# A change to a kernel

A Trainium2 kernel in raw Bass. Each change is traced through the code before it is run; then its result is given, and at the end why.

## The inputs

From the reference program:

~~~python
kernel_name = 'mk_prb_d1_jaxref_r8_678f8f'
_drawn_inputs = setup_inputs
def setup_inputs(seed: int=0):
    np.random.seed(seed)
    _w = jnp.asarray
    def _L0_attn_setup():
        import jax, jax.numpy as jnp
        import numpy as np
        B, T, H = (4, 512, 256)
        G_EPS = 0.5
        LN_EPS = 1e-05
        INIT_STD = 0.02
        def _g_log(x):
            return jnp.where(x >= 0, jnp.log(jax.nn.relu(x) + G_EPS), -jax.nn.softplus(-x))
        key = jax.random.key(seed)
        ks = jax.random.split(key, 4)
        return {'hidden_states': jax.random.normal(ks[0], (B, T, H), jnp.float32), 'W_z': jax.random.normal(ks[1], (H, H), jnp.float32) * INIT_STD, 'b_z': jnp.zeros((H,), jnp.float32), 'W_h': jax.random.normal(ks[2], (H, H), jnp.float32) * INIT_STD, 'b_h': jnp.zeros((H,), jnp.float32), 'ln_w': jnp.ones((H,), jnp.float32), 'ln_b': jnp.zeros((H,), jnp.float32), 'h0': jax.random.normal(ks[3], (H,), jnp.float32) * INIT_STD}
    _L0_attn_in = _L0_attn_setup()
    def _L0_ffn_setup():
        import jax, jax.numpy as jnp
        import numpy as np
        NUM_EXPERTS = 8
        TOP_K = 2
        HIDDEN = 256
        FFN = 704
        BATCH, SEQ = (2, 128)
        key = jax.random.key(seed)
        ks = jax.random.split(key, 5)
        scale = 0.02
        hidden_states = jax.random.normal(ks[0], (BATCH, SEQ, HIDDEN), dtype=jnp.float32)
        w_gate = jax.random.normal(ks[1], (NUM_EXPERTS, HIDDEN), dtype=jnp.float32) * scale
        w1 = jax.random.normal(ks[2], (NUM_EXPERTS, FFN, HIDDEN), dtype=jnp.float32) * scale
        w2 = jax.random.normal(ks[3], (NUM_EXPERTS, HIDDEN, FFN), dtype=jnp.float32) * scale
        w3 = jax.random.normal(ks[4], (NUM_EXPERTS, FFN, HIDDEN), dtype=jnp.float32) * scale
        return {'hidden_states': hidden_states, 'w_gate': w_gate, 'w1': w1, 'w2': w2, 'w3': w3}
    _L0_ffn_in = _L0_ffn_setup()
    _d = {'L0_attn_hidden_states': _L0_attn_in['hidden_states'], 'L0_attn_W_z': _L0_attn_in['W_z'], 'L0_attn_b_z': _L0_attn_in['b_z'], 'L0_attn_W_h': _L0_attn_in['W_h'], 'L0_attn_b_h': _L0_attn_in['b_h'], 'L0_attn_ln_w': _L0_attn_in['ln_w'], 'L0_attn_ln_b': _L0_attn_in['ln_b'], 'L0_attn_h0': _L0_attn_in['h0'], 'L0_ffn_w_gate': _L0_ffn_in['w_gate'], 'L0_ffn_w1': _L0_ffn_in['w1'], 'L0_ffn_w2': _L0_ffn_in['w2'], 'L0_ffn_w3': _L0_ffn_in['w3']}
    _x0 = _d['L0_attn_hidden_states']
    _d['L0_attn_hidden_states'] = jax.random.normal(jax.random.fold_in(jax.random.key(seed), 1), (2, 1024, 256), dtype=_x0.dtype)
    del _x0
    return _d
def setup_inputs(seed=0):
    import zlib
    import numpy as np
    out = dict(_drawn_inputs(seed))
    spreads = {'L0_attn_b_z': (0.0, 1.18),
     'L0_attn_b_h': (0.0, 0.939),
     'L0_attn_ln_w': (1.0, 0.2),
     'L0_attn_ln_b': (0.0, 0.389)}
    factors = {'L0_attn_h0': 64.0,
     'L0_ffn_w_gate': 6.286,
     'L0_ffn_w1': 5.52,
     'L0_ffn_w2': 5.451,
     'L0_ffn_w3': 5.452,
     'L0_attn_W_h': 6.592}
    for name, (base, spread) in spreads.items():
        noise = np.random.default_rng([zlib.crc32(name.encode()), seed]).standard_normal(out[name].shape)
        drawn = base * np.exp(spread * noise) if base else spread * noise
        out[name] = jnp.asarray(drawn.astype(out[name].dtype))
    for name, factor in factors.items():
        out[name] = (out[name] * factor).astype(out[name].dtype)
    return out
~~~

## The kernel

This version passes the check below. Parts that the changes do not touch are left out, as marked.

~~~python
import concourse.bass as bass
from concourse import mybir
from contextlib import ExitStack
P = 128
B, T, D = 2, 1024, 256
NTOK = B * T
NT = NTOK // P
Q = D // P
E, F = 8, 704
NTILES = (2 * NTOK + E * (P - 1)) // P
ORDER = (0, 2, 1, 3)
AT = (0, 0, 1, 2)
DEEP = 4
NCOL = -(-NTILES // DEEP) * DEEP + DEEP
LOOP = 4
SURE = 2 * NTOK // P + 1
FULL = F // P
HC = FULL + 1
TAIL = F - FULL * P
W13 = Q * 2 * F
WMAIN = W13 + FULL * D
WALL = WMAIN + D
LOADS = 5 * 16
PARTS_OF_H = 4
PIECES = 4
WP = WALL // PIECES
SMALL = [("wg", Q * E), ("bias", 2 * Q), ("h0", Q), ("wzh", Q * 2 * D), ("ln", 2 * D)]
FIRST = Q * E + 3 * Q
CH = 512
NCH = NTOK // CH
LN_EPS = 1e-5
NSTAT = B * (T + 1) * D
XD = D + 2
PARTS = [(0, 256), (256, 512), (512, F)]
SPLIT = 512
WARM = 96
FILL = 8
LAST_FILL = 12
BIG = 3.0e38
def build_program(nc, x, small, w_main, w_tail, out, xn_dram):
    fp32, f32r, i32 = mybir.dt.float32, mybir.dt.float32r, mybir.dt.int32
    u32, bf16 = mybir.dt.uint32, mybir.dt.bfloat16
    ALU, ACT, AX = mybir.AluOpType, mybir.ActivationFunctionType, mybir.AxisListType
    ds = bass.ds
    ctx = ExitStack()
    with ctx:
        def sb(name, shape, dt=fp32):
            return ctx.enter_context(nc.sbuf_tensor(name, shape, dt))
        def sem(name):
            return ctx.enter_context(nc.semaphore(name))
# ... lines 51 to 54 left out
        M = xnT_M[:, :].rearrange("p (g t) -> p g t", g=4)
        U = sb("U", [P, 2 * NTOK])
        Ug = U[:, :].rearrange("p (g t) -> p g t", g=4)
        A = sb("A", [P, 2 * NTOK])
# ... lines 59 to 64 left out
        def grid(v):
            return v.rearrange("p (q n) -> p q n", q=Q)
        def chunk_of(v, c):
            return grid(v[:, :])[:, :, c * CH:(c + 1) * CH]
        nns = [grid(tmp[:, 2 + c, :]) for c in range(NCH)]
        l2s = [grid(tmp[:, c, :]) for c in range(2)] + nns[2:]
        g_h = tflat[:, 0:F]
# ... lines 72 to 76 left out
        xT = sb("xT", [P, 2, 2, D], f32r)
        onehot_tile = hT[:, :, :].rearrange("p a n -> p (a n)")[:, 0:2 * NT * NCOL]
        onehot_pos = xT[:, :, :, :].rearrange("p a b n -> p a (b n)")
        work = sb("work", [P, DEEP * (XD + D)])
# ... lines 81 to 93 left out
        nmean = sb("nmean", [P, NT])
        ident = sb("ident", [P, P])
        tri = sb("tri", [P, P])
        ones = sb("ones", [P, P])
# ... lines 98 to 104 left out
        w12 = sb("w12", [P, 2, NT])
        first_pick = sb("first_pick", [P, NCOL])
        wrow = sb("wrow", [P, NCOL + 1])
        slot_i = sb("slot_i", [P, 3, 2 * NT], i32)
        scol = sb("scol", [P, 1], u32)
        gidx = sb("gidx", [P, NCOL], u32)
        sidx = sb("sidx", [P, NCOL], u32)
        eid = sb("eid", [P, NCOL], i32)
        tiles = sb("tiles", [P, 1], i32)
        plan_col = sb("plan_col", [P, 2])
        tiles_whole = sb("tiles_whole", [P, 1], i32)
        plan = sb("plan", [P, NCOL + 1], i32)
        u0 = sb("u0", [P, 4])
        u0t = sb("u0t", [P, 6, Q])
        gst = sb("gst", [P, 8, 6])
        gs = sb("gs", [P, 16])
        st3 = sb("st3", [P, 2, 6])
        mv3 = sb("mv3", [P, 2, 2])
        std = sb("std", [P, NT])
        at = [0]
        def ut(cols):
            at[0] += cols
            return work[:, at[0] - cols:at[0]]
        logit = ut(NT * E)
        t_a, t_b, hot1, hot2, slots = (ut(NT * E) for _ in range(5))
        tot = ut(E * NT)
        cum = ut(E * NT)
        keep = ut(E * NT)
        m12 = ut(2 * NT)
        idx8 = ut(2 * NT)
        slot_f, pos_f, tile_f, id_f = (ut(2 * NT) for _ in range(4))
        cnt, one8 = (ut(E) for _ in range(2))
        thr = ut(E * NT)
        dtab, dpad, dtok = (ut(NCOL) for _ in range(3))
        pad_row = ut(NCOL)
        hflat = hst[:, :]
        ht_at = [0]
        def pt(cols):
            ht_at[0] += cols
            return hflat[:, ht_at[0] - cols:ht_at[0]]
        cmp8 = pt(NCOL * E)
        ntile, tend, tstart, last = (pt(E) for _ in range(4))
        when = pt(3 * (E - 1))
        plan_f, eid_f = pt(NCOL + 1), pt(NCOL)
        PS = ctx.enter_context(nc.psum_tensor("PS", [P, 8 * 512], fp32))
        up_wide = PS[:, 0:2 * 512].rearrange("p (n m c) -> p n m c", n=2, m=2)
        w1_ps = [up_wide[:, :, 0, :], PS[:, 2 * 512:2 * 512 + F - SPLIT]]
        w3_ps = [up_wide[:, :, 1, :], PS[:, 2 * 512 + F - SPLIT:2 * 512 + 2 * (F - SPLIT)]]
        sls = [sl[:, 0:SPLIT].rearrange("p (n c) -> p n c", n=2), sl[:, SPLIT:F]]
        g_hs = [g_h[:, 0:SPLIT].rearrange("p (n c) -> p n c", n=2), g_h[:, SPLIT:F]]
        hT_ps = PS[:, 3 * 512:3 * 512 + HC * P]
        xT_ps = PS[:, 5 * 512:5 * 512 + D].rearrange("p (q n) -> p q n", q=Q)
        y_ps = PS[:, 6 * 512:6 * 512 + D]
        stat_ps = PS[:, 7 * 512:7 * 512 + 4]
        tr_ps = PS[:, 7 * 512:8 * 512]
        cumh_ps = PS[:, 7 * 512:8 * 512]
        xT0_ps, xT1_ps = (PS[:, b * 512:b * 512 + D].rearrange("p (q n) -> p q n", q=Q) for b in (7, 6))
        k_ps = PS[:, 0:2 * CH]
        yh_ps = PS[:, 2 * CH:4 * CH]
        cum_ps = PS[:, 4 * CH:6 * CH]
        rank_ps = PS[:, 6 * 512:6 * 512 + NT * E]
        tot_ps = PS[:, 6 * 512 + 128:6 * 512 + 128 + NT * E]
        table_ps = PS[:, 6 * 512 + 256:6 * 512 + 256 + NCOL]
        plan_ps = PS[0:1, 7 * 512 + D:7 * 512 + D + 2 * NCOL]
        logit_ps = PS[:, 7 * 512:7 * 512 + NT * E]
        warm_ps = PS[:, 7 * 512 + 256:7 * 512 + 256 + P]
        s_x = [sem(f"x_loaded{g}") for g in range(8)]
        s_small = sem("small_inputs_loaded")
        s_large = sem("projections_loaded")
        s_raw = sem("expert_loaded")
        s_const = sem("constants_made")
        s_pool = sem("pool_steps")
        s_dve = sem("dve_steps")
        s_act = sem("act_steps")
        s_xn = sem("xn_tiles_by_pool_ready")
        s_xo = sem("xn_tiles_by_act_ready")
        s_xnd = sem("xn_stored")
        s_xtr = sem("xn_transposed")
        s_xnT = sem("xnT_ready")
        s_lg = sem("logits_done")
        s_mr = sem("group_scales_ready")
        s_pick = sem("picks_ready")
        s_rank = sem("ranks_done")
        s_pos = sem("onehots_ready")
        s_posu = sem("onehots_used")
        s_idx = sem("tables_ready")
        s_gix = sem("gather_table_ready")
        s_rw = sem("routing_weights_ready")
        s_ws = sem("row_weights_ready")
        s_wl = sem("last_row_weights_ready")
        s_fill = sem("x_copied_to_result")
        s_ab = sem("attention_added")
        s_col = sem("plan_columns_ready")
        s_row = sem("plan_rows_ready")
        s_eid = sem("tile_experts_ready")
        s_ctl = sem("tile_plan_ready")
        s_zin = sem("gap_ready")
        s_zex = sem("gap_exp_done")
        s_u0a = sem("u0_exp_done")
        s_u0b = sem("u0_logs_done")
        s_u0i = sem("u0_inputs_ready")
        s_nb = sem("minus_b_h_ready")
        s_kp = sem("k_projected")
        s_k = sem("k_and_h_projected")
        s_kb = sem("kb_ready")
        s_yr = sem("k_and_h_read")
        s_e = sem("act_chain")
        s_l1 = sem("l1_ready")
        s_l3 = sem("l3_ready")
        s_ex = sem("l2_exp_done")
        s_l2 = sem("l2_ready")
        s_c = sem("c_ready")
        s_cum = sem("cumsum_done")
        s_cumh = sem("half_cumsum_done")
        s_E = sem("cumsum_read")
        s_Eh = sem("half_cumsum_read")
        s_uc = [sem(f"u_chunk_steps{c}") for c in range(4)]
# ... lines 222 to 225 left out
        s_sc = sem("scatter_column_ready")
        s_xt = sem("x_tile_transposed")
        s_xhi = sem("x_hi_ready")
        s_xlo = sem("x_lo_ready")
        s_up = sem("up_done")
# ... lines 231 to 262 left out
        def hold(eng, s, value):
            eng.wait_ge(s, value)
            eng.nop(nofuse=True)
        def tail(eng, tile, end=None, drain=None):
            used = eng.value_load(tiles[0:1, 0:1], min_val=SURE, max_val=NTILES)
            def nest(j):
                with eng.If(used > j):
                    tile((j - 1) // LOOP, (j - 1) % LOOP)
                    if j + 1 < NTILES:
                        nest(j + 1)
                    if drain:
                        drain(j)
                    eng.nop(nofuse=True)
            nest(SURE)
            if end:
                end(used)
        def wslot(e, part, a):
            return wflat[:, ds(e % 2 * (2 * WALL) + (a + part * WALL), WP)]
# ... lines 281 to 299 left out
                def row(w, a, b):
                    return w[ds(e, 1)][:, :, a:b].rearrange("a p n -> (a p) n")
# ... lines 302 to 307 left out
        def _(pool):
            n = [0]
            def step(ins):
                n[0] += 1
                ins.then_inc(s_pool, 1)
                pool.wait_ge(s_pool, n[0])
            pool.memset(ident[:, :], 0.0).then_inc(s_const, 1)
            pool.memset(ones[:, :], 1.0).then_inc(s_const, 1)
            pool.memset(tri[:, :], 1.0).then_inc(s_const, 1)
# ... lines 317 to 319 left out
            pool.wait_ge(s_const, 6)
            pool.affine_select(out=ident[:, :], in_=ident[:, :], compare_op=ALU.not_equal, fill=1.0, base=0,
                               pattern=[[-1, P]], channel_multiplier=1).then_inc(s_const, 1)
            pool.affine_select(out=tri[:, :], in_=tri[:, :], compare_op=ALU.is_gt, fill=0.0, base=0,
# ... lines 324 to 326 left out
            pool.iota(iota_c[:, :], [[1, P]], base=0, channel_multiplier=0,
                      allow_small_or_imprecise_dtypes=True).then_inc(s_const, 1)
            pool.iota(id_f.rearrange("p (k t) -> p k t", k=2), [[NTOK, 2], [P, NT]], base=1, channel_multiplier=1,
                      allow_small_or_imprecise_dtypes=True).then_inc(s_const, 1)
            pool.iota(pad_row, [[0, NCOL]], base=NTOK + 1, channel_multiplier=1,
                      allow_small_or_imprecise_dtypes=True).then_inc(s_const, 1)
            pool.memset(eps[:, :], LN_EPS).then_inc(s_const, 1)
            pool.wait_ge(s_const, 13)
# ... lines 335 to 341 left out
            def gather(j):
                if j >= DEEP:
                    pool.wait_ge(s_xt, j - DEEP + 1)
                    pool.wait_ge(s_ws, j - DEEP + 1)
                k = j % DEEP
                pool.indirect_dma_start(xg[:, k, :], None, xn_dram,
                                        bass.IndirectOffsetOnAxis(gidx[:, j:j + 1], 0)).then_inc(s_gt[k], 16)
            def rows_added(j, parts):
                if j:
                    pool.wait_ge(s_st, 16 * j)
                if j == 0:
                    pool.wait_ge(s_fill, 16)
                if parts:
                    pool.wait_ge(s_ab, 16 * parts)
            def scatter(j, parts):
                rows_added(j, parts)
                pool.wait_ge(s_y, j + 2)
                pool.indirect_dma_start(out, bass.IndirectOffsetOnAxis(sidx[:, j:j + 1], 0),
                                        ysb[:, j % DEEP, :], None, compute_op=ALU.add).then_inc(s_st, 16)
            def add_attention(j, before, parts):
                pool.wait_ge(s_p2, 4 * parts)
                rows_added(j, before)
                for m in range(before, parts):
                    pool.dma_start(out[4 * m * P:4 * (m + 1) * P, :].rearrange("(t p) d -> p t d", p=P),
                                   xn[:, 4 * m:4 * m + 4, :], accum_op=ALU.add).then_inc(s_ab, 16)
            def split_due(before, j):
                done = pool.value_load(plan[0:1, ds(j + 1, 1)], min_val=0, max_val=PIECES * (E - 1))
                with pool.If(before < done):
                    with pool.Fori(before, done) as p:
                        part = pool.snap(p % PIECES * WP)
                        hold(pool, s_hi, p + (PIECES + 1))
                        lo, hi = (wslot(p // PIECES + 1, n, part) for n in (1, 0))
                        pool.tensor_tensor(lo, raw[:, ds(part, WP)], hi.bitcast(fp32), ALU.subtract).then_inc(s_w, 1)
                return done
# ... lines 376 to 400 left out
            def drain(j):
                if j + DEEP < NTILES:
                    pool.wait_ge(s_gt[j % DEEP], 16 * ((j + DEEP) // DEEP + 1))
# ... lines 404 to 417 left out
        def _(act):
# ... lines 419 to 427 left out
            def chain(ins):
                e_steps[0] += 1
                ins.then_inc(s_e, 1)
                act.wait_ge(s_e, e_steps[0])
            def deviations(g):
                act.wait_ge(s_var0, g + 1)
                act.activation(std[:, 4 * g:4 * g + 4], mv[:, 4 * g:4 * g + 4, 1], ACT.Sqrt,
                               bias=eps[:, :]).then_inc(s_std0, 1)
            def normal(g):
                act.wait_ge(s_mr, g + 1)
                t = 4 * g + 1
                act.activation(xn[:, t, :], xn[:, t, :], ACT.Identity, scale=rstd[:, t:t + 1],
                               bias=nmean[:, t:t + 1]).then_inc(s_xo, 1)
            def evacuate(m):
                act.wait_ge(s_xtr, m + 1)
                act.activation(xnT[:, :, 2 * P * m:2 * P * (m + 1)].rearrange("p q (t n) -> p t q n", t=2),
                               PS[:, (4 + m % 2) * 512:(5 + m % 2) * 512].rearrange("p (t q n) -> p t q n", t=2, q=Q),
                               ACT.Copy).then_inc(s_xnT, 1)
            def k_part(c):
                act.wait_ge(s_kp, c + 1)
                for q in range(Q):
                    act.activation(chunk_of(U, c)[:, q, :], k_ps[:, q * CH:(q + 1) * CH], ACT.Identity,
                                   bias=bias_sb[:, 0, q:q + 1]).then_inc(s_kb, 1)
            def k_log(c):
                l1 = chunk_of(A, c)
                act.wait_ge(s_kb, 2 * c + 2)
                chain(act.activation(l1, chunk_of(U, c), ACT.Abs))
                chain(act.activation(l1, l1, ACT.Exp, scale=-1.0))
                act.activation(l1, l1, ACT.Ln, bias=1.0).then_inc(s_l1, 1)
            def h_part(c):
                act.wait_ge(s_k, c + 1)
                for sign, dst, b in ((1.0, chunk_of(xnT_M, c), bias_sb[:, 1, :]), (-1.0, nns[c], nbias[:, :])):
                    for q in range(Q):
                        act.activation(dst[:, q, :], yh_ps[:, q * CH:(q + 1) * CH], ACT.Relu,
                                       scale=sign, bias=b[:, q:q + 1]).then_inc(s_yr, 1)
            def h_log(c):
                act.wait_ge(s_yr, 4 * c + 4)
                act.activation(chunk_of(xnT_M, c), chunk_of(xnT_M, c), ACT.Ln, scale=2.0, bias=1.0).then_inc(s_l3, 1)
            def h_exp(c):
                act.wait_ge(s_yr, 4 * c + 4)
                if c >= 2:
                    act.wait_ge(s_uc[c], 1)
                act.activation(l2s[c], nns[c], ACT.Exp, scale=-1.0).then_inc(s_ex, 1)
            def h_log1p(c):
                act.wait_ge(s_ex, c + 1)
                act.activation(l2s[c], l2s[c], ACT.Ln, bias=1.0).then_inc(s_l2, 1)
# ... lines 474 to 500 left out
            def x_hi(j, slot, src=xT_ps):
                act.wait_ge(s_xt, j + 1)
                act.activation(xT[:, slot, 0, :].rearrange("p (q n) -> p q n", q=Q), src, ACT.Copy).then_inc(s_xhi, 1)
            def row_weight(j):
                k = j % DEEP
                act.wait_ge(s_gt[k], 16 * (j // DEEP + 1))
                act.activation(wrow[:, j:j + 1], xg[:, k, D:D + 1], ACT.Identity, scale=first_pick[:, j:j + 1],
                               bias=xg[:, k, D + 1:D + 2]).then_inc(s_ws, 1)
# ... lines 509 to 524 left out
            def h_hi(j):
                act.wait_ge(s_ht, j + 1)
                act.wait_ge(s_dn, j + 0)
                act.activation(hT[:, 0, :], hT_ps, ACT.Copy).then_inc(s_hhi, 1)
            def silu(j):
                for n in range(2):
                    act.wait_ge(s_up, 2 * j + (n + 1))
                    act.activation(sls[n], w1_ps[n], ACT.Silu).then_inc(s_silu, 1)
            def split_due(before, j):
                done = act.value_load(plan[0:1, ds(j + 1, 1)], min_val=0, max_val=PIECES * (E - 1))
                with act.If(before < done):
                    with act.Fori(before, done) as p:
                        part = act.snap(p % PIECES * WP)
                        hold(act, s_raw, p // PIECES * LOADS + 2 * LOADS)
                        act.activation(wslot(p // PIECES + 1, 0, part), raw[:, ds(part, WP)], ACT.Copy).then_inc(s_hi, 1)
                return done
# ... lines 541 to 547 left out
            def y_copy(j):
                act.wait_ge(s_dn, j + 1)
                act.wait_ge(s_ws, j + 1)
                if j >= DEEP:
                    act.wait_ge(s_st, 16 * (j - DEEP + 1))
                act.activation(ysb[:, j % DEEP, :], y_ps, ACT.Copy, scale=wrow[:, j:j + 1]).then_inc(s_y, 1)
            def decay(r):
                act.wait_ge(s_D, r + 1)
                act.activation(Dg[:, r, :], Dg[:, r, :], ACT.Exp).then_inc(s_De, 1)
            def increment(r):
                g = ORDER[r]
                act.wait_ge(s_Em, r + 1)
                act.activation(Ug[:, g, :], Ug[:, g, :], ACT.Exp).then_inc(s_Ee, 1)
            def scan_log(r):
                g = ORDER[r]
                act.wait_ge(s_S, r + 1)
                act.activation(Ug[:, g, :], Ug[:, g, :], ACT.Ln).then_inc(s_lS, 1)
            def deviation():
                act.wait_ge(s_var, 1)
                act.activation(gs[:, 15:16], stat_ps[:, 2:3], ACT.Sqrt, scale=1.0 / (NSTAT - 1)).then_inc(s_std, 1)
            def normal_exp(r):
                g = ORDER[r]
                act.wait_ge(s_norm, 1)
                act.activation(Ag[:, g, :], Ag[:, g, :], ACT.Exp, scale=gs[:, 8:9], bias=gs[:, 9:10]).then_inc(s_hx, 1)
            def row_deviations(h):
                act.wait_ge(s_p1, 3 * (4 * h + 4))
                act.activation(std[:, 8 * h:8 * h + 8], mv[:, 8 * h:8 * h + 8, 1], ACT.Sqrt,
                               bias=eps[:, :]).then_inc(s_std3, 1)
# ... lines 576 to 605 left out
            def roots(j):
                if j == 18:
                    deviation()
                else:
                    row_deviations((j - 23) // 4)
# ... lines 611 to 639 left out
            def last_copy(used):
                hold(act, s_ws, used)
                act.activation(wrow[:, NCOL:NCOL + 1], wrow[:, ds(used - 1, 1)], ACT.Copy).then_inc(s_wl, 1)
                act.wait_ge(s_wl, 1)
                hold(act, s_dn, used)
                act.activation(hst[:, 0:D], y_ps, ACT.Copy, scale=wrow[:, NCOL:NCOL + 1]).then_inc(s_y, 1)
            tail(act, tile, last_copy)
        @block.vector
        def _(dve):
            n = [0]
            def step(ins):
                n[0] += 1
                ins.then_inc(s_dve, 1)
                dve.wait_ge(s_dve, n[0])
# ... lines 654 to 657 left out
            def scales(g):
                group = slice(4 * g, 4 * g + 4)
                dve.wait_ge(s_std0, g + 1)
                step(dve.reciprocal(rstd[:, group], std[:, group]))
                dve.scalar_tensor_tensor(nmean[:, group], mv[:, group, 0], -1.0, rstd[:, group], ALU.mult,
                                         ALU.mult).then_inc(s_mr, 1)
# ... lines 664 to 690 left out
            def te(v):
                return v.rearrange("p (t e) -> p t e", e=E)
            def over_e(v):
                return v.rearrange("p (t a) -> p t a", a=1).to_broadcast([P, NT, E])
# ... lines 695 to 718 left out
            step(dve.tensor_tensor_scan(cum, keep, tot, 0.0, ALU.mult, ALU.add))
            step(dve.tensor_copy(cnt, cum.rearrange(et, e=E)[:, :, NT - 1]))
            step(dve.tensor_scalar(eid_f[:, 0:NT], iota_c[:, 0:NT], float(P), None, ALU.mult))
            step(dve.tensor_tensor(thr.rearrange(et, e=E), cnt.rearrange("p (e a) -> p e a", a=1).to_broadcast([P, E, NT]),
                                   eid_f[:, 0:NT].rearrange("p (a t) -> p a t", a=1).to_broadcast([P, E, NT]), ALU.is_gt))
            step(dve.tensor_reduce(ntile, thr.rearrange(et, e=E), AX.X, ALU.add))
            step(dve.tensor_scalar(ntile, ntile, 1.0, None, ALU.max))
            step(dve.tensor_tensor_scan(tend, one8, ntile, 0.0, ALU.mult, ALU.add))
            step(dve.tensor_tensor(tstart, tend, ntile, ALU.subtract))
            step(dve.tensor_tensor(cum, cum, tot, ALU.subtract))
            step(dve.scalar_tensor_tensor(cum.rearrange(et, e=E), tstart.rearrange("p (e a) -> p e a", a=1)
                                          .to_broadcast([P, E, NT]), float(P), cum.rearrange(et, e=E), ALU.mult, ALU.add))
            step(dve.tensor_tensor(te(slots), cum.rearrange("p (e t) -> p t e", e=E), te(rank_ps), ALU.add))
            for k, hot in ((0, hot1), (1, hot2)):
                step(dve.tensor_tensor(t_a, hot, slots, ALU.mult))
                step(dve.tensor_reduce(slot_f[:, k * NT:(k + 1) * NT], te(t_a), AX.X, ALU.add))
            step(dve.tensor_copy(slot_i[:, 0, :], slot_f))
            step(dve.tensor_scalar(slot_i[:, 1, :], slot_i[:, 0, :], P - 1, None, ALU.bitwise_and))
            step(dve.tensor_scalar(slot_i[:, 2, :], slot_i[:, 0, :], 7, None, ALU.logical_shift_right))
            step(dve.tensor_copy(pos_f, slot_i[:, 1, :]))
            step(dve.tensor_copy(tile_f, slot_i[:, 2, :]))
            oh = onehot_tile.rearrange("p (s c) -> p s c", c=NCOL)
            step(dve.tensor_tensor(oh, iota_c[:, 0:NCOL].rearrange("p (a c) -> p a c", a=1).to_broadcast([P, 2 * NT, NCOL]),
                                   tile_f.rearrange("p (s a) -> p s a", a=1).to_broadcast([P, 2 * NT, NCOL]), ALU.is_equal))
            step(dve.tensor_tensor(oh, oh.bitcast(fp32), id_f.rearrange("p (s a) -> p s a", a=1)
                                   .to_broadcast([P, 2 * NT, NCOL]), ALU.mult))
            n_at = len(AT) - 1
            def plan_columns():
                here = id_f[:, 0:1]
                step(dve.tensor_scalar(cmp8[:, 0:E], tend, here, None, ALU.is_lt))
                dve.tensor_scalar(last, tend, -1.0, None, ALU.add)
                dve.tensor_scalar(tiles[:, :], tend[:, E - 1:E], float(SURE), None, ALU.max)
                when3 = when.rearrange("p (a e) -> p a e", a=n_at)
                for k, at in enumerate(AT[1:]):
                    dve.tensor_scalar(when3[:, k, 1:], tstart[:, 1:E - 1], float(at), None, ALU.add)
                    dve.tensor_scalar(when3[:, k, 0:1], tstart[:, 0:1], float(at), None, ALU.add)
                step(dve.tensor_reduce(eid_f[:, 0:1], cmp8[:, 0:E], AX.X, ALU.add))
                dve.tensor_scalar(plan_col[:, 0:1], eid_f[:, 0:1], float(E - 1), None, ALU.min)
                dve.tensor_scalar(tiles_whole[:, :], tiles[:, :], -1, None, ALU.add)
                step(dve.tensor_tensor(when3, when3, last[:, 0:E - 1].rearrange("p (a e) -> p a e", a=1)
                                       .to_broadcast([P, n_at, E - 1]), ALU.min))
                step(dve.tensor_scalar(when, when, here, None, ALU.is_lt))
                dve.tensor_reduce(plan_f[:, 0:1], when, AX.X, ALU.add)
                step(dve.tensor_reduce(plan_f[:, 1:2], when[:, 0:E - 1], AX.X, ALU.add))
                dve.tensor_tensor(plan_col[:, 1:2], plan_f[:, 0:1], plan_f[:, 1:2], ALU.add).then_inc(s_col, 1)
                dve.memset(plan[0:1, 0:1], 0)
            def plan_rows():
                dve.wait_ge(s_row, 1)
                dve.tensor_copy(eid[0:1, :], plan_ps[:, 0:NCOL])
                dve.tensor_copy(plan[0:1, 1:NCOL + 1], plan_ps[:, NCOL:2 * NCOL]).then_inc(s_ctl, 1)
                dve.wait_ge(s_ctl, 1)
                dve.sem_inc(s_eid, 1)
            for m in range(2 * NT // 4):
                if m >= 2:
                    dve.wait_ge(s_posu, m - 1)
                dve.tensor_tensor(onehot_pos[:, m % 2, :].rearrange("p (s c) -> p s c", c=P),
                                  iota_c[:, :].rearrange("p (a c) -> p a c", a=1).to_broadcast([P, 4, P]),
                                  pos_f[:, 4 * m:4 * m + 4].rearrange("p (s a) -> p s a", a=1).to_broadcast([P, 4, P]),
                                  ALU.is_equal).then_inc(s_pos, 1)
            dve.wait_ge(s_posu, 2 * NT // 4)
            step(dve.tensor_copy(dtab, table_ps))
            step(dve.scalar_tensor_tensor(dpad, dtab, 0.0, pad_row, ALU.is_equal, ALU.mult))
            step(dve.tensor_scalar(dtab, dtab, -1.0, None, ALU.add))
            step(dve.tensor_scalar(dtok, dtab, float(NTOK), float(-NTOK), ALU.is_ge, ALU.mult))
            step(dve.tensor_tensor(dtok, dtok, dtab, ALU.add))
            dve.tensor_scalar(gidx[:, :], dtok, 0.0, None, ALU.max).then_inc(s_gix, 1)
            step(dve.tensor_scalar(first_pick[:, :], dtab, float(NTOK), None, ALU.is_lt))
            step(dve.tensor_tensor(dpad, dpad, dtok, ALU.add))
            dve.tensor_copy(sidx[:, :], dpad).then_inc(s_idx, 1)
            dve.wait_ge(s_idx, 1)
            u_steps, a_steps = [0] * NCH, [0] * NCH
            def u_step(c, ins):
                u_steps[c] += 1
                ins.then_inc(s_uc[c], 1)
            def a_step(c, ins):
                a_steps[c] += 1
                ins.then_inc(s_ac[c], 1)
            def u_wait(c):
                dve.wait_ge(s_c, c + 1)
                if u_steps[c]:
                    dve.wait_ge(s_uc[c], u_steps[c])
            def softplus(c):
                dve.wait_ge(s_l1, c + 1)
                dve.scalar_tensor_tensor(chunk_of(A, c), chunk_of(U, c), 0.0, chunk_of(A, c), ALU.max,
                                         ALU.add).then_inc(s_c, 1)
            def add_l3(c):
                dve.wait_ge(s_l3, c + 1)
                u_wait(c)
                u_step(c, dve.tensor_tensor(chunk_of(U, c), chunk_of(U, c), chunk_of(xnT_M, c), ALU.add))
            def less_n(c):
                dve.wait_ge(s_yr, 4 * c + 4)
                u_wait(c)
                u_step(c, dve.tensor_tensor(chunk_of(U, c), chunk_of(U, c), nns[c], ALU.subtract))
            def less_l2(c):
                dve.wait_ge(s_l2, c + 1)
                u_wait(c)
                u_step(c, dve.tensor_tensor(chunk_of(U, c), chunk_of(U, c), l2s[c], ALU.subtract))
            def add_cumsum(c):
                dve.wait_ge(s_cum, c + 1)
                u_wait(c)
                u_step(c, dve.tensor_tensor(chunk_of(U, c), chunk_of(U, c), grid(cum_ps), ALU.add))
                ins = dve.tensor_tensor(chunk_of(A, c), chunk_of(A, c), grid(cum_ps), ALU.add)
                a_step(c, ins)
                dve.wait_ge(s_ac[c], 1)
                dve.sem_inc(s_E, 1)
            def add_half(c, q):
                n = 2 * (c - 2) + (1 - q)
                dve.wait_ge(s_cumh, n + 1)
                u_wait(c)
                u_step(c, dve.tensor_tensor(chunk_of(U, c)[:, q, :], chunk_of(U, c)[:, q, :], cumh_ps, ALU.add))
                a_step(c, dve.tensor_tensor(chunk_of(A, c)[:, q, :], chunk_of(A, c)[:, q, :], cumh_ps, ALU.add))
            def x_lo(j, slot, src=xT_ps):
                dve.wait_ge(s_xhi, j + 1)
                hi, lo = (xT[:, slot, n, :].rearrange("p (q n) -> p q n", q=Q) for n in range(2))
                dve.tensor_tensor(lo, src, hi.bitcast(fp32), ALU.subtract).then_inc(s_xlo, 1)
            def h_lo(j):
                dve.wait_ge(s_hhi, j + 1)
                dve.tensor_tensor(hT[:, 1, :], hT_ps, hT[:, 0, :].bitcast(fp32), ALU.subtract).then_inc(s_hlo, 1)
            def gate(j):
                for n in range(2):
                    dve.wait_ge(s_silu, 2 * j + (n + 1))
                    dve.tensor_tensor(g_hs[n], sls[n], w3_ps[n], ALU.mult).then_inc(s_g, 1)
            def run_max(r):
                g = ORDER[r]
                for c in (2 * (g % 2), 2 * (g % 2) + 1):
                    dve.wait_ge(s_uc[c], u_steps[c])
                dve.tensor_tensor_scan(M[:, g, :], Ug[:, g, :], Ug[:, g, :], u0[:, g:g + 1],
                                       ALU.max, ALU.max).then_inc(s_M, 1)
            def max_steps(r):
                g = ORDER[r]
                dve.wait_ge(s_M, r + 1)
                dve.tensor_tensor(Dg[:, r, 0:1], u0[:, g:g + 1], M[:, g, 0:1], ALU.subtract)
                dve.tensor_tensor(Dg[:, r, 1:T], M[:, g, 0:T - 1], M[:, g, 1:T], ALU.subtract).then_inc(s_D, 1)
            def less_max(r):
                g = ORDER[r]
                dve.tensor_tensor(Ug[:, g, :], Ug[:, g, :], M[:, g, :], ALU.subtract).then_inc(s_Em, 1)
            def run_scan(r):
                g = ORDER[r]
                dve.wait_ge(s_De, r + 1)
                dve.wait_ge(s_Ee, r + 1)
                dve.tensor_tensor_scan(Ug[:, g, :], Dg[:, r, :], Ug[:, g, :], 1.0, ALU.mult,
                                       ALU.add).then_inc(s_S, 1)
            def plus_max(r):
                g = ORDER[r]
                dve.wait_ge(s_lS, r + 1)
                dve.tensor_tensor(Ug[:, g, :], Ug[:, g, :], M[:, g, :], ALU.add).then_inc(s_L, 1)
            def logh(r):
                g = ORDER[r]
                dve.wait_ge(s_L, r + 1)
                for c in (2 * (g % 2), 2 * (g % 2) + 1):
                    dve.wait_ge(s_ac[c], a_steps[c])
                dve.tensor_tensor(Ag[:, g, :], Ug[:, g, :], Ag[:, g, :], ALU.subtract).then_inc(s_lh, 1)
            def log_stats(r):
                g = ORDER[r]
                dve.wait_ge(s_lh, r + 1)
                for m in (2 * g, 2 * g + 1):
                    ins = dve.bn_stats(gst[:, m, :], A[:, 512 * m:512 * (m + 1)])
                return ins
            def sums():
                step(log_stats(3))
                step(dve.bn_aggr(gs[:, 0:2], gst[:, :, :].rearrange("p a b -> p (a b)")))
                step(dve.tensor_reduce(gs[:, 2:3], u0[:, :], AX.X, ALU.add))
                dve.scalar_tensor_tensor(gs[:, 3:4], gs[:, 0:1], float(2 * NTOK), gs[:, 2:3], ALU.mult,
                                         ALU.add).then_inc(s_mean_in, 1)
            def squares():
                dve.wait_ge(s_mean, 1)
                step(dve.tensor_scalar(gs[:, 4:5], stat_ps[:, 0:1], 1.0 / NSTAT, None, ALU.mult))
                step(dve.tensor_scalar(gs[:, 5:6], gs[:, 0:1], gs[:, 4:5], None, ALU.subtract))
                step(dve.scalar_tensor_tensor(gs[:, 6:7], gs[:, 5:6], gs[:, 5:6], gs[:, 1:2], ALU.mult, ALU.add))
                step(dve.tensor_scalar(gs[:, 10:14], u0[:, :], gs[:, 4:5], None, ALU.subtract))
                step(dve.tensor_tensor(gs[:, 10:14], gs[:, 10:14], gs[:, 10:14], ALU.mult))
                step(dve.tensor_reduce(gs[:, 14:15], gs[:, 10:14], AX.X, ALU.add))
                dve.scalar_tensor_tensor(gs[:, 7:8], gs[:, 6:7], float(2 * NTOK), gs[:, 14:15], ALU.mult,
                                         ALU.add).then_inc(s_var_in, 1)
            def normaliser():
                dve.wait_ge(s_std, 1)
                step(dve.reciprocal(gs[:, 8:9], gs[:, 15:16]))
                step(dve.scalar_tensor_tensor(gs[:, 9:10], gs[:, 4:5], -1.0, gs[:, 8:9], ALU.mult, ALU.mult))
                dve.sem_inc(s_norm, 1)
            def row_stats(m):
                rows = xn[:, 2 * m:2 * m + 2, :]
                dve.wait_ge(s_htr, m + 1)
                dve.tensor_tensor(rows, tr_ps.rearrange("p (t d) -> p t d", t=2), rows, ALU.add).then_inc(s_p1, 1)
                dve.wait_ge(s_p1, 3 * m + 1)
                for t in range(2):
                    ins = dve.bn_stats(st3[:, t, :], xn[:, 2 * m + t, :])
                ins.then_inc(s_p1, 1)
                dve.wait_ge(s_p1, 3 * m + 2)
                for t in range(2):
                    ins = dve.bn_aggr(mv[:, 2 * m + t, :], st3[:, t, :])
                ins.then_inc(s_p1, 1)
            def row_scales(h):
                dve.wait_ge(s_std3, h + 1)
                dve.reciprocal(rstd[:, 8 * h:8 * h + 8], std[:, 8 * h:8 * h + 8]).then_inc(s_rs3, 1)
                dve.wait_ge(s_rs3, h + 1)
            def last_norm(m):
                for t in range(2 * m, 2 * m + 2):
                    ins = dve.scalar_tensor_tensor(xn[:, t, :], xn[:, t, :], mv[:, t, 0:1], lnwb[:, 0, :],
                                                   ALU.subtract, ALU.mult)
                ins.then_inc(s_p2, 1)
                dve.wait_ge(s_p2, 2 * m + 1)
                for t in range(2 * m, 2 * m + 2):
                    ins = dve.scalar_tensor_tensor(xn[:, t, :], xn[:, t, :], rstd[:, t:t + 1], lnwb[:, 1, :],
                                                   ALU.mult, ALU.add)
                ins.then_inc(s_p2, 1)
            softplus(0)
            softplus(1)
            plan_columns()
            add_cumsum(0)
            x_lo(0, 0, xT0_ps)
            less_l2(0)
            less_l2(1)
            add_cumsum(1)
            x_lo(1, 1, xT1_ps)
            softplus(2)
            dve.wait_ge(s_u0b, 2)
            step(dve.tensor_tensor(u0t[:, 5, :], u0t[:, 3, :], u0t[:, 4, :], ALU.subtract))
            for b in range(B):
                step(dve.tensor_tensor(u0[:, :].rearrange("p (q b) -> p q b", b=B)[:, :, b], u0t[:, 5, :],
                                       u0t[:, 0, :], ALU.add))
            gate(0)
            plan_rows()
            h_lo(0)
            add_l3(0)
            softplus(3)
            def between(j):
                if j == 1:
                    less_n(0)
                if j == 2:
                    less_n(2)
                if j in (4, 5, 6, 7):
                    add_half(j // 2, 1 - j % 2)
                if j == 3:
                    run_max(0)
                if j in (8, 9):
                    run_max(j - 6)
                if j in (10, 12):
                    run_scan(j - 10)
                if 13 <= j <= 16:
                    plus_max(j - 13)
                if 20 <= j <= 27:
                    row_stats(j - 20)
            def after(j):
                if j == 1:
                    add_l3(1)
                    less_n(1)
                if j == 2:
                    less_n(3)
                if j == 3:
                    max_steps(0)
                    less_max(0)
                if j == 4:
                    run_max(1)
                if j == 5:
                    max_steps(1)
                    less_max(1)
                if j == 6:
                    add_l3(2)
                    add_l3(3)
                if j == 7:
                    less_l2(2)
                    less_l2(3)
                if j in (8, 9):
                    max_steps(j - 6)
                    less_max(j - 6)
                if j in (11, 12):
                    run_scan(1 if j == 11 else 3)
                if 13 <= j <= 16:
                    logh(j - 13)
                    if j < 16:
# ... lines 989 to 1009 left out
            for i in range(8):
                for u in range(LOOP):
                    tile(i, u, True)
            tail(dve, tile)
        @block.tensor
        def _(pe):
            pe.wait_ge(s_const, 5)
            def warm(times):
                for _ in range(times):
                    pe.matmul(warm_ps, ones_b[:, :], ones_b[:, :], start=True, stop=True)
            warm(WARM)
            pe.wait_ge(s_const, 13)
            pe.wait_ge(s_small, 16)
            def project(c, mat, parts=(0, 1, 2, 3)):
                base = 2 * CH * mat
                if c and mat == 0:
                    pe.wait_ge(s_kb, 2 * c)
                if c and mat == 1:
                    pe.wait_ge(s_yr, 4 * c)
                for n in parts:
                    qo, q = n // Q, n % Q
                    ins = pe.matmul(PS[:, base + qo * CH:base + (qo + 1) * CH],
                                    wzh_sb[:, q, mat, qo * P:(qo + 1) * P], xnT[:, q, c * CH:(c + 1) * CH],
                                    start=(q == 0), stop=(q == Q - 1))
                if n == 3:
                    ins.then_inc(s_k if mat else s_kp, 1)
            def cumsum(c):
                pe.wait_ge(s_c, c + 1)
                if c:
                    pe.wait_ge(s_E, c)
                pe.matmul(cum_ps[:, 0:CH], tri[:, :], chunk_of(A, c)[:, 0, :], start=True, stop=True)
                pe.matmul(cum_ps[:, CH:2 * CH], ones[:, :], chunk_of(A, c)[:, 0, :], start=True, stop=False)
                pe.matmul(cum_ps[:, CH:2 * CH], tri[:, :], chunk_of(A, c)[:, 1, :], start=False,
                          stop=True).then_inc(s_cum, 1)
            def half_cumsum(c, q):
                n = 2 * (c - 2) + (1 - q)
                pe.wait_ge(s_c, c + 1)
                if n:
                    pe.wait_ge(s_ac[(n - 1) // 2 + 2], (n - 1) % 2 + 1)
                if q:
                    pe.matmul(cumh_ps, ones[:, :], chunk_of(A, c)[:, 0, :], start=True, stop=False)
                pe.matmul(cumh_ps, tri[:, :], chunk_of(A, c)[:, q, :], start=(q == 0), stop=True).then_inc(s_cumh, 1)
            def logits(k):
                pe.wait_ge(s_xnT, k + 1)
                for t in (2 * k, 2 * k + 1):
                    for q in range(Q):
                        ins = pe.matmul(logit_ps[:, t * E:(t + 1) * E], xnT[:, q, t * P:(t + 1) * P],
                                        wg_sb[:, q, :], start=(q == 0), stop=(q == Q - 1))
                return ins
            for m in range(NT // 2):
                pe.wait_ge(s_xn, 3 * (m // 2) + (3 if m % 2 else 1))
                pe.wait_ge(s_xo, m // 2 + 1)
                if m >= 2:
                    pe.wait_ge(s_xnT, m - 1)
                for t in range(2):
                    for q in range(Q):
                        col = (4 + m % 2) * 512 + (t * Q + q) * P
                        ins = pe.transpose(PS[:, col:col + P], xn[:, 2 * m + t, q * P:(q + 1) * P], ident[:, :])
                ins.then_inc(s_xtr, 1)
                if m < 2:
                    warm(FILL)
                else:
                    if m == 2:
                        pe.wait_ge(s_large, 16)
                        pe.wait_ge(s_xnT, 2)
                    project(0, (m - 2) // 4, ((m - 2) % 4,))
                if m:
                    logits(m - 1)
            logits(NT // 2 - 1).then_inc(s_lg, 1)
            project(0, 1, (2, 3))
            project(1, 0)
            pe.wait_ge(s_pick, 1)
            pe.matmul(rank_ps, tri_b[:, :], pick_b[:, :], start=True, stop=True)
            pe.matmul(tot_ps, ones_b[:, :], pick_b[:, :], start=True, stop=True).then_inc(s_rank, 1)
            project(1, 1)
            project(2, 0)
            project(2, 1)
            for m in range(2 * NT // 4):
                pe.wait_ge(s_pos, m + 1)
                for s in range(4):
                    r = 4 * m + s
                    ins = pe.matmul(table_ps, onehot_pos[:, m % 2, s * P:(s + 1) * P],
                                    onehot_tile[:, r * NCOL:(r + 1) * NCOL], start=(r == 0), stop=(r == 2 * NT - 1))
                ins.then_inc(s_posu, 1)
                if 3 <= m < 7:
                    project(3, 0, (m - 3,))
            def x_tile(j, k, val, dst=xT_ps):
                pe.wait_ge(s_gt[k], val)
                for q in range(Q):
                    ins = pe.transpose(dst[:, q, :], xg[:, k, q * P:(q + 1) * P], ident[:, :])
                ins.then_inc(s_xt, 1)
            project(3, 1)
            cumsum(0)
            x_tile(0, 0, 16, xT0_ps)
            x_tile(1, 1, 16, xT1_ps)
            cumsum(1)
            def either(e, products):
                if isinstance(e, int):
                    products(e % 2)
                    return
                with pe.If(e % 2 > 0):
                    products(1)
                with pe.Else():
                    products(0)
            def up(j, slot, e, late=None):
                pe.wait_ge(s_xlo, j + 1)
                hold(pe, s_w, PIECES * e + (PIECES - 1))
                def products(w):
                    for parts in ((0, 1), (2,)):
                        if late and 2 in parts:
                            late()
                        for q in range(Q):
                            for xpart, wpart in ((0, 0), (0, 1), (1, 0)):
                                for n in parts:
                                    at, cols = 512 * n, 2 * (PARTS[n][1] - PARTS[n][0])
                                    ins = pe.matmul(PS[:, at:at + cols], xT[:, slot, xpart, q * P:(q + 1) * P],
                                                    wbuf[:, w, wpart, q * 2 * F + at:q * 2 * F + at + cols],
                                                    start=(q == 0 and xpart == 0 and wpart == 0),
                                                    stop=(q == Q - 1 and xpart == 1))
                        ins.then_inc(s_up, 1)
                either(e, products)
            def down(j, e):
                pe.wait_ge(s_w, PIECES * e + PIECES)
                pe.wait_ge(s_y, j + 1)
                hold(pe, s_hhi, j + 1)
                def products(w):
                    for hpart, wparts in ((0, (0, 1)), (1, (0,))):
                        if hpart:
                            hold(pe, s_hlo, j + 1)
                        for c in range(HC):
                            for wpart in wparts:
                                ins = pe.matmul(y_ps, hT[:, hpart, c * P:(c + 1) * P],
                                                wbuf[:, w, wpart, W13 + c * D:W13 + (c + 1) * D],
                                                start=(c == 0 and hpart == 0 and wpart == 0),
                                                stop=(c == HC - 1 and hpart == 1))
                    ins.then_inc(s_dn, 1)
                either(e, products)
            def h_tile(j):
                for c in range(HC):
                    if c * P in (0, SPLIT):
                        pe.wait_ge(s_g, 2 * j + (2 if c else 1))
                    a = min(c * P, F - P)
                    ins = pe.transpose(hT_ps[:, c * P:(c + 1) * P], g_h[:, a:a + P], ident[:, :])
                ins.then_inc(s_ht, 1)
            pe.wait_ge(s_kb, 2 * NCH)
            up(0, 0, 0, lambda: pe.wait_ge(s_yr, 4 * NCH))
            pe.wait_ge(s_col, 1)
            for n in range(2):
                ins = pe.matmul(plan_ps[:, n * NCOL:(n + 1) * NCOL], plan_col[:, n:n + 1], ident[:, 0:NCOL], start=True, stop=True)
            ins.then_inc(s_row, 1)
            pe.wait_ge(s_E, 2)
            h_tile(0)
            pe.wait_ge(s_eid, 1)
            def expert(j):
                return pe.value_load(eid[0:1, ds(j, 1)], min_val=0, max_val=E - 1)
            r_before, r_e = pe.alloc_register("expert_before"), pe.alloc_register("expert")
            pe.reg_mov(r_before, 0)
            pe.reg_mov(r_e, expert(1))
            def sum_all(src, col, s_in, s_out):
                pe.wait_ge(s_in, 1)
                pe.matmul(stat_ps[:, col:col + 1], ones[:, :], src, start=True, stop=True).then_inc(s_out, 1)
            def h_back(m):
                pe.wait_ge(s_hx, 2 if m < 4 else 4)
                if m:
                    pe.wait_ge(s_p1, 3 * m - 2)
                for t in range(2):
                    for q in range(Q):
                        col, at = (t * Q + q) * P, q * NTOK + (2 * m + t) * P
                        ins = pe.transpose(tr_ps[:, col:col + P], A[:, at:at + P], ident[:, :])
                ins.then_inc(s_htr, 1)
            def between(j):
                if j in (4, 5, 6, 7):
                    half_cumsum(j // 2, 1 - j % 2)
                if 20 <= j <= 27:
                    h_back(j - 20)
            def behind(j):
                if j == 17:
                    sum_all(gs[:, 3:4], 0, s_mean_in, s_mean)
                if j == 18:
                    sum_all(gs[:, 7:8], 2, s_var_in, s_var)
            def tile(i, u, hooks=False):
                j = LOOP * i + (1 + u)
                before, e = (pe.snap(r, min_val=0, max_val=E - 1) for r in (r_before, r_e))
                up(j, (1 + u) % 2, e)
                if not isinstance(j, int) or j < NTILES - 1:
                    x_tile(j + 1, (2 + u) % DEEP, 16 * i + 16 * ((2 + u) // DEEP + 1))
                if hooks:
                    between(j)
                down(j - 1, before)
                if hooks:
                    behind(j)
                pe.reg_mov(r_before, e)
                pe.reg_mov(r_e, expert(j + 1))
                h_tile(j)
            for i in range(8):
                for u in range(LOOP):
                    tile(i, u, True)
            def last_down(used):
                warm(LAST_FILL)
                down(used - 1, pe.snap(r_before, min_val=0, max_val=E - 1))
            tail(pe, tile, last_down)
def kernel(**inputs):
    import numpy as _np
    import concourse.bacc as _bacc
    from concourse import mybir as _mybir
    from concourse.bass_utils import run_bass_kernel_spmd as _run
    a = {k: _np.ascontiguousarray(v) for k, v in inputs.items()}
    w1, w2, w3 = a["L0_ffn_w1"], a["L0_ffn_w2"], a["L0_ffn_w3"]
    up = _np.concatenate([w[:, a:b] for a, b in PARTS for w in (w1, w3)], 1).transpose(0, 2, 1).reshape(E, Q, P, 2 * F).transpose(0, 2, 1, 3)
    dn = w2.transpose(0, 2, 1)
    main = _np.concatenate([up.reshape(E, P, W13),
                            dn[:, 0:FULL * P].reshape(E, FULL, P, D).transpose(0, 2, 1, 3).reshape(E, P, FULL * D)], 2)
    zh = _np.stack([a["L0_attn_W_z"].T, a["L0_attn_W_h"].T], 1)
# ... lines 1223 to 1238 left out
    args = [nc.dram_tensor(n, v.shape, f32, kind="ExternalInput").ap() for n, v in arrays.items()]
    args.append(nc.dram_tensor("out", [NTOK + P, D], f32, kind="ExternalOutput").ap())
    args.append(nc.dram_tensor("xn_dram", [NTOK, XD], f32).ap())
# ... lines 1242 to 1245 left out
~~~

## The check

Each version is built for the chip and then run in the instruction-level simulator with its race detector on. The run must end, and the outputs must be finite and agree with the reference within bounds. A version can fail by a data race, a semaphore race, a deadlock, NaN or inf, wrong values, a read of memory that it has not written, or a refusal by the build. The simulator fills memory that was never written with NaN and refuses most reads of bytes that still belong to an earlier tile.

## Change 1, to the kernel above

~~~diff
--- before.py
+++ after.py
@@ -165,7 +165,7 @@
         rank_ps = PS[:, 6 * 512:6 * 512 + NT * E]
         tot_ps = PS[:, 6 * 512 + 128:6 * 512 + 128 + NT * E]
         table_ps = PS[:, 6 * 512 + 256:6 * 512 + 256 + NCOL]
-        plan_ps = PS[0:1, 7 * 512 + D:7 * 512 + D + 2 * NCOL]
+        plan_ps = PS[0:1, 6 * 512 + D:6 * 512 + D + 2 * NCOL]
         logit_ps = PS[:, 7 * 512:7 * 512 + NT * E]
         warm_ps = PS[:, 7 * 512 + 256:7 * 512 + 256 + P]
         s_x = [sem(f"x_loaded{g}") for g in range(8)]
@@ -764,6 +764,7 @@
                 dve.memset(plan[0:1, 0:1], 0)
             def plan_rows():
                 dve.wait_ge(s_row, 1)
+                dve.wait_ge(s_xt, 2)
                 dve.tensor_copy(eid[0:1, :], plan_ps[:, 0:NCOL])
                 dve.tensor_copy(plan[0:1, 1:NCOL + 1], plan_ps[:, NCOL:2 * NCOL]).then_inc(s_ctl, 1)
                 dve.wait_ge(s_ctl, 1)
@@ -926,6 +927,7 @@
             plan_columns()
             add_cumsum(0)
             x_lo(0, 0, xT0_ps)
+            plan_rows()
             less_l2(0)
             less_l2(1)
             add_cumsum(1)
@@ -937,7 +939,6 @@
                 step(dve.tensor_tensor(u0[:, :].rearrange("p (q b) -> p q b", b=B)[:, :, b], u0t[:, 5, :],
                                        u0t[:, 0, :], ALU.add))
             gate(0)
-            plan_rows()
             h_lo(0)
             add_l3(0)
             softplus(3)
@@ -1101,6 +1102,10 @@
             project(3, 1)
             cumsum(0)
             x_tile(0, 0, 16, xT0_ps)
+            pe.wait_ge(s_col, 1)
+            for n in range(2):
+                ins = pe.matmul(plan_ps[:, n * NCOL:(n + 1) * NCOL], plan_col[:, n:n + 1], ident[:, 0:NCOL], start=True, stop=True)
+            ins.then_inc(s_row, 1)
             x_tile(1, 1, 16, xT1_ps)
             cumsum(1)
             def either(e, products):
@@ -1151,20 +1156,16 @@
                     a = min(c * P, F - P)
                     ins = pe.transpose(hT_ps[:, c * P:(c + 1) * P], g_h[:, a:a + P], ident[:, :])
                 ins.then_inc(s_ht, 1)
-            pe.wait_ge(s_kb, 2 * NCH)
-            up(0, 0, 0, lambda: pe.wait_ge(s_yr, 4 * NCH))
-            pe.wait_ge(s_col, 1)
-            for n in range(2):
-                ins = pe.matmul(plan_ps[:, n * NCOL:(n + 1) * NCOL], plan_col[:, n:n + 1], ident[:, 0:NCOL], start=True, stop=True)
-            ins.then_inc(s_row, 1)
-            pe.wait_ge(s_E, 2)
-            h_tile(0)
-            pe.wait_ge(s_eid, 1)
             def expert(j):
                 return pe.value_load(eid[0:1, ds(j, 1)], min_val=0, max_val=E - 1)
             r_before, r_e = pe.alloc_register("expert_before"), pe.alloc_register("expert")
             pe.reg_mov(r_before, 0)
+            pe.wait_ge(s_eid, 1)
             pe.reg_mov(r_e, expert(1))
+            pe.wait_ge(s_kb, 2 * NCH)
+            up(0, 0, 0, lambda: pe.wait_ge(s_yr, 4 * NCH))
+            pe.wait_ge(s_E, 2)
+            h_tile(0)
             def sum_all(src, col, s_in, s_out):
                 pe.wait_ge(s_in, 1)
                 pe.matmul(stat_ps[:, col:col + 1], ones[:, :], src, start=True, stop=True).then_inc(s_out, 1)
~~~

### Trace

1. Hunks in order.
- H1: `plan_ps` moves from bank 7 to bank 6, partition 0. `NTILES` = (4096+1016)//128 = 39, `NCOL` = 40+4 = 44, so columns 256..343 of the bank.
- H2: `plan_rows` gains `dve.wait_ge(s_xt, 2)`.
- H3/H4: `plan_rows()` moves from after `gate(0)` to after `x_lo(0, 0, xT0_ps)`.
- H5: the `s_col` wait and both plan matmuls (increment `s_row`) move between `x_tile(0, ...)` and `x_tile(1, ...)`.
- H6: the `s_eid` wait and `expert(1)` now precede `up(0, ...)`; the `s_kb` and `s_E` waits are kept.

2. Bank 6 contents: `rank_ps` 0..127, `tot_ps` 128..255, `table_ps` 256..299, `xT1_ps` and `y_ps` 0..255. `plan_ps` overlaps `table_ps` on partition 0. Is the table read before the overwrite? DVE runs `step(dve.tensor_copy(dtab, table_ps))`, which waits for completion. The `s_col` increment comes later on DVE, in `plan_columns`, and PE waits `s_col` >= 1. The reads of `rank_ps` also sit under an earlier `step`. Closed by `pe.wait_ge(s_col, 1)`.

3. Plan matmuls: operands unchanged, output [1, 44] fp32 inside one bank, each `start=True, stop=True`. The second start clears bits of the bank, not data (the Trainium skill, PSUM — Partial Sum Buffer), so the first row survives. No accumulation group is open in bank 6: the table group ended at `r == 31`.

4. DVE read of `plan_ps` against the PE transposes of `x_tile(1)` into bank 6 columns 0..255, same quadrant 0. `s_xt` reaches 2 on the last transpose of tile 1, and H2 waits for it. Closed. The next PE write to bank 6 is `down(0)` into `y_ps`, behind `pe.wait_ge(s_eid, 1)`, raised only after `dve.wait_ge(s_ctl, 1)`. Also closed.

5. ACT in bank 6. `x_lo(1, 1, xT1_ps)` waits `s_xhi` >= 2 and subtracts `hi` from `xT1_ps`, so `x_hi(1, ...)` copies out of bank 6. Its printed wait is `act.wait_ge(s_xt, j + 1)`, that is `s_xt` >= 2. `plan_rows` is now released by the very same value and reads bank 6, partition 0. Does anything order the two? `plan_rows` waits `s_row`, `s_xt`; the last `s_xhi` wait before it on DVE is >= 1, from `x_lo(0)`. So DVE does not wait for `x_hi(1)`. The same PSUM page states that a ScalarE read with a VectorE read in one bank × quadrant collides, even at disjoint columns.

6. The converse order, ACT waiting for DVE's copy. Increments after the copy: `s_ctl`, `s_eid`, `s_uc[0]`, `s_uc[1]`, `s_E` = 2, `s_xlo` = 2. Printed ACT functions wait on `s_uc[c]` only for c >= 2. The ACT call site of `x_hi(1)` is left out. ACT reads `plan` in `split_due` and needs some wait for it, but in the passing version `s_ctl` came after `x_lo(1)`, which needs `s_xhi` = 2, so an ACT wait on `s_ctl`, `s_eid` or `s_row` cannot precede `x_hi(1)`; the ACT stream is unchanged. For the same reason in the old order: could ACT wait on `s_E` >= 2 or `s_uc[0]` first? No printed line does. `h_exp(2)` waits `s_uc[2]`, first raised by `less_n(2)` after `x_lo(1)`, so it also follows `x_hi(1)`. The two reads are unordered.

7. In the old layout `plan_ps` sat in bank 7, and `plan_rows` followed both `x_lo` calls, hence both `x_hi` copies. The move removes that order and puts the read into the bank ACT is reading.

8. Deadlock? PE waits `s_col`; DVE before `plan_columns` needs `s_l1` = 2 via `s_kb` = 4 and `s_kp` = 2, earlier PE work. `cumsum(0)` needs only `s_c` = 1. `plan_rows` needs `s_xt` = 2: gather 1 (needs `gidx`, written earlier) and `s_col`. `cumsum(1)` waits `s_E` >= 1 from `add_cumsum(0)`, before `plan_rows`. `s_eid` then precedes `up(0)`, which needs `s_xlo` = 1, already raised. `x_hi(0)` might stand behind ACT work needing later DVE steps, but `less_l2(0)` already followed `x_lo(0)`. `gate(0)` waits `s_silu` after `up(0)`; no cycle.

9. Bank 7: removing the plan write leaves `xT0_ps` alone there until `half_cumsum`. `h_tile(0)` writes banks 3 and 4; `pe.wait_ge(s_E, 2)` still guards `cum_ps`. The `eid` load follows `s_eid`. `dve.memset(plan[0:1, 0:1], 0)` touches column 0, the copy columns 1..44; `plan_rows` is nearer to it, with `add_cumsum(0)` and its wait between. Semaphore totals are unchanged; `s_xt` has one producer.

10. Weighing: values, legality and liveness hold. The one fault is the DVE read of `plan_ps` and the ACT read of `xT1_ps` in bank 6, quadrant 0, both released by `s_xt` = 2 with nothing between them. The doubt is whether the detector flags two reads at disjoint columns. The forecast is a PSUM bank conflict.

Verdict before the run: it fails with a data race (chance of passing: 30 in 100).

### Result

The version failed with a data race.

~~~text
PsumBankConflict: PSUM bank conflict (core 0): DVE READ(PS) and the earlier Activation READ(PS) both use PSUM bank 6, partitions 0-31, and nothing orders them: the earlier instruction is Activation instruction #67 and engine DVE is only synchronized with Activation instructions through #66.
Prior Instruction I-3018 : ACT Activation wait:S[x_tile_transposed]>=2 out=[dt.float32r@xT_set+512:[[1024, 128], [1, 256]]] in=[dt.float32@PS_set+3072:[[4096, 128], [1, 256]], 0, 1, 0] func=ActivationFunctionType.Copy  update:S[x_hi_ready]++1
Current Instruction I-6009 : DVE TensorCopy wait:S[x_tile_transposed]>=2 out=[dt.int32@eid_set:[[44, 1], [1, 44]]] in=[dt.float32@PS_set+3328:[[4096, 1], [1, 44]]] 
~~~

## Trying a fix

Step 5 found this. The message's DVE I-6009 is the `eid` copy in `plan_rows`; I-3018 is `x_hi(1)`, Activation instruction #67, in bank 6, partitions 0-31. DVE must wait for that copy's completion, `s_xhi` >= 2, which also covers `s_xt` >= 2.

~~~diff
--- before.py
+++ after.py
@@ -765,5 +765,5 @@
             def plan_rows():
                 dve.wait_ge(s_row, 1)
-                dve.wait_ge(s_xt, 2)
+                dve.wait_ge(s_xhi, 2)
                 dve.tensor_copy(eid[0:1, :], plan_ps[:, 0:NCOL])
                 dve.tensor_copy(plan[0:1, 1:NCOL + 1], plan_ps[:, NCOL:2 * NCOL]).then_inc(s_ctl, 1)
~~~

`x_hi(1)` raises `s_xhi` to 2 only after its read, and waits for both transposes itself, so both conflicts on bank 6 are closed. The wait adds a dependence on ACT reaching `x_hi(1)` before `less_l2(0)` and `add_cumsum(1)` run. No printed ACT wait before that point likely needs them, but the call site is left out, so a deadlock is the main remaining risk. No count or space changes. Chance of passing: 87 in 100.

The patched version passed the check.

The run confirms that the reported pair is now ordered and that the patched version runs to its end with correct values; it was not run on a chip. The patch cures the fault and keeps every move of the change. It gives up the overlap of the plan read with `x_hi(1)`, and holds DVE's later steps behind that copy. The forecast's liveness rested on left-out ACT lines. Calling `plan_rows()` after `x_lo(1, 1, xT1_ps)` would likely also supply the order; no run tested that.

## Why change 1 failed

The rule comes from the Trainium skill, PSUM — Partial Sum Buffer: two engines that access one bank × quadrant at the same time collide, a ScalarE read with a VectorE read at disjoint columns included. Before the change `plan_ps` lay in bank 7, and `plan_rows()` followed `x_lo(1, 1, xT1_ps)`, which waits for the second `x_hi`. By that page a chip raises `PSUM_COLLISION` and mostly returns wrong data when the reads overlap in time, here into `eid`, `plan` or `xT`.

The trace in hindsight. Step 5 decided it. One clause of step 6 does not follow: `s_row` is raised on PE, in the passing version after `up(0, ...)`, which waits for `s_xlo` >= 1 and not for `s_xlo` = 2, so the argument from `x_lo(1)` covers `s_ctl` and `s_eid` but not `s_row`. The conclusion stands, because `s_row` is raised before DVE's copy and an ACT wait on it could not order ACT after that copy. The list of increments in step 6 also leaves out `s_ac[1]`, which `add_cumsum(1)` raises between the copy and `x_lo(1)`; no printed ACT line waits on it. Step 5 inferred the source of `x_hi(1)` from `x_lo(1, 1, xT1_ps)`, and step 6 argued about ACT's waits, both with the ACT call site left out; the message bears out both conclusions. Step 8's liveness also rested partly on left-out ACT lines; the patched version ran to its end. The doubt of step 10 is settled: the detector flags two reads at disjoint columns of one bank.

To carry over. When a PSUM view moves to another bank or its read moves earlier, list every engine that touches that bank × quadrant, readers included. A wait on the producer's semaphore orders a reader against TensorE but not against another engine's reader released by the same value.
